# A change to a kernel

A Trainium2 kernel in raw Bass. Each change is traced through the code before it is run; then its result is given, and at the end why.

## The inputs

From the reference program:

~~~python
kernel_name = 'mk_perceiver_d1_seqx_r4_c18f9a'
~~~

The reference program's inputs, by name, type and shape:

~~~text
x: float32 [32, 64, 256]
ctx_1024: float32 [32, 1601, 256]
L0_xattn_W_Q: float32 [256, 256]
L0_xattn_b_Q: float32 [256]
L0_xattn_W_K: float32 [256, 256]
L0_xattn_b_K: float32 [256]
L0_xattn_W_V: float32 [256, 256]
L0_xattn_b_V: float32 [256]
L0_xattn_W_O: float32 [256, 256]
L0_xattn_b_O: float32 [256]
L0_attn_Win: float32 [256, 1024]
L0_attn_bin: float32 [1024]
L0_attn_Wx: float32 [512, 48]
L0_attn_bx: float32 [48]
L0_attn_Wdt: float32 [16, 512]
L0_attn_bdt: float32 [512]
L0_attn_A_log: float32 [512, 16]
L0_attn_Dp: float32 [512]
L0_attn_Wout: float32 [512, 256]
L0_attn_bout: float32 [256]
L0_ffn_router_w: float32 [8, 256]
L0_ffn_router_b: float32 [8]
L0_ffn_w1: float32 [8, 1024, 256]
L0_ffn_b1: float32 [8, 1024]
L0_ffn_w2: float32 [8, 256, 1024]
L0_ffn_b2: float32 [8, 256]
~~~

## The kernel

This version passes the check below. Parts that the changes do not touch are left out, as marked.

~~~python
import concourse.bass as bass
from concourse import mybir
from contextlib import ExitStack
F32 = mybir.dt.float32
F32R = mybir.dt.float32r
ACT = mybir.ActivationFunctionType
ALU = mybir.AluOpType
AX = mybir.AxisListType.X
P = 128
BATCH, LATENTS, DIM = 32, 64, 256
KEYS = 1601
TOK = BATCH * LATENTS
TT = TOK // P
# ... lines 14 to 19 stand in the diff
KI = INNER // P
EXPERTS, FF = 8, 1024
KF = FF // P
CHUNKS = [(0, 512), (512, 512), (1024, 512), (1536, KEYS - 1536)]
TILES = [(s, min(P, KEYS - s)) for s in range(0, KEYS, P)]
NT = len(TILES)
KEYS_EVEN = KEYS + KEYS % 2
VW = HD + 1
class Names:
    pass
def even(n):
    return n + n % 2
def column_tiles(v):
    return v.rearrange("(m p) -> p m", p=P)
def normalize_and_transpose(nc, tag, x_tok, xn, xn_T, ident, clear=None, load=None):
    with ExitStack() as ctx:
        stats = ctx.enter_context(nc.sbuf_tensor(f"{tag}_stats", [P, TT, 6], F32))
        mean_var = ctx.enter_context(nc.sbuf_tensor(f"{tag}_mean_var", [P, TT, 2], F32))
        rstd = ctx.enter_context(nc.sbuf_tensor(f"{tag}_rstd", [P, TT], F32))
        banks = [ctx.enter_context(nc.psum_tensor(f"{tag}_T{i}", [P, BANK], F32)) for i in range(8)]
        stats_ready = ctx.enter_context(nc.semaphore(f"{tag}_stats_ready"))
        var_ready = ctx.enter_context(nc.semaphore(f"{tag}_var_ready"))
        rooted = ctx.enter_context(nc.semaphore(f"{tag}_rooted"))
        inverted = ctx.enter_context(nc.semaphore(f"{tag}_inverted"))
        normed = ctx.enter_context(nc.semaphore(f"{tag}_normed"))
        transposed = ctx.enter_context(nc.semaphore(f"{tag}_transposed"))
        block = ctx.enter_context(nc.Block())
        GROUPS = 4
        GT = TT // GROUPS
        if load is not None:
# ... lines 50 to 52 left out
        if clear is not None:
# ... lines 54 to 57 left out
        def _(dve):
            def statistics(g):
# ... lines 60 to 65 left out
                nc.vector.tensor_scalar(rstd[:, g * GT:(g + 1) * GT], mean_var[:, g * GT:(g + 1) * GT, 1], EPS, None,
                                        ALU.add).then_inc(var_ready, 1)
            def normalize(g):
# ... lines 69 to 72 left out
                for t in range(g * GT, (g + 1) * GT):
                    nc.vector.tensor_scalar(xn[:, t, :], x_tok[:, t, :], mean_var[:, t, 0:1], rstd[:, t:t + 1],
                                            ALU.subtract, ALU.mult).then_inc(normed, 1)
            for g in range(GROUPS):
# ... lines 77 to 79 left out
            normalize(GROUPS - 1)
        @block.tensor
        def _(pe):
            for g in range(GROUPS):
                pe.wait_ge(normed, (g + 1) * GT)
                for k in range(KD):
                    for j in range(GT):
                        last = nc.tensor.transpose(banks[g * KD + k][:, j * P:(j + 1) * P],
                                                   xn[:, g * GT + j, k * P:(k + 1) * P], ident[:, :])
                    last.then_inc(transposed, 1)
        @block.scalar
        def _(act):
# ... lines 92 to 94 left out
            def copy(g):
                for k in range(KD):
                    act.wait_ge(transposed, g * KD + k + 1)
                    nc.scalar.copy(xn_T[:, k, g * BANK:(g + 1) * BANK], banks[g * KD + k][:, :])
            for g in range(GROUPS):
# ... lines 100 to 102 left out
            copy(GROUPS - 2)
            copy(GROUPS - 1)
def load_constants(nc, d, s):
    with ExitStack() as ctx:
        loaded = ctx.enter_context(nc.semaphore("constants_loaded"))
        filled = ctx.enter_context(nc.semaphore("constants_filled"))
# ... lines 109 to 114 left out
        def _(pool):
            nc.gpsimd.memset(s.ident[:, :], 0.0).then_inc(filled, 1)
            pool.wait_ge(filled, 1)
            nc.gpsimd.affine_select(out=s.ident[:, :], in_=s.ident[:, :], compare_op=ALU.not_equal, fill=1.0,
                                    base=0, pattern=[[-1, P]], channel_multiplier=1).then_inc(filled, 1)
def project_queries(nc, d, s, xn_T):
    with ExitStack() as ctx:
        wq = ctx.enter_context(nc.sbuf_tensor("wq", [P, KD, DIM], F32))
# ... lines 123 to 128 stand in the diff
        hi_made = ctx.enter_context(nc.semaphore("weights_hi_made"))
        projected = ctx.enter_context(nc.semaphore("q_projected"))
        copied = ctx.enter_context(nc.semaphore("q_copied"))
        block = ctx.enter_context(nc.Block())
        @block.sync
        def _(sp):
            for dst, src in ((wq, d.W_Q), (wk, d.W_K), (wv, d.W_V)):
                sp.dma_start(dst[:, :, :], src.rearrange("(k p) n -> p k n", p=P)).then_inc(loaded, 16)
            sp.dma_start(bq[:, :], column_tiles(d.b_Q), allow_slow_non_contiguous=True).then_inc(loaded, 16)
# ... lines 138 to 151 stand in the diff
            dve.wait_ge(loaded, 80)
            nc.vector.tensor_copy(s.wk_hi[:, :, :], wk[:, :, :]).then_inc(hi_made, 1)
            nc.vector.tensor_copy(s.wv_hi[:, :, :], wv[:, :, :]).then_inc(hi_made, 1)
            dve.wait_ge(hi_made, 2)
            for lo, whole, hi in ((s.wk_lo, wk, s.wk_hi), (s.wv_lo, wv, s.wv_hi)):
                nc.vector.tensor_tensor(lo[:, :, :], whole[:, :, :], hi[:, :, :].bitcast(F32), ALU.subtract) \
# ... lines 158 to 163 stand in the diff
            n = 0
# ... lines 165 to 171 stand in the diff
                                                start=(k == 0), stop=(k == KD - 1))
                    last.then_inc(projected, 1)
                    n += 1
        @block.scalar
        def _(act):
            n = 0
# ... lines 178 to 185 stand in the diff
for c in range(len(CHUNKS)):
    for unit in [("k", m, c) for m in range(KD)] + [("v", j) for j in (2 * c, 2 * c + 1) if 2 * j < NT]:
        UNITS += [unit] + waiting[:2]
        waiting = waiting[2:]
    UNITS += waiting
    waiting = [("max", pair, c) for pair in range(HEADS // 2)]
UNITS += waiting
UNITS += [("row", m) for m in range(KD)]
WORK_BANKS = 3
NU = len(UNITS)
UNITS += [None] * (-NU % WORK_BANKS)
# ... lines 197 to 204 left out
STORE_CREDIT = 16
def attention(nc, d, s, batches=BATCH):
    with ExitStack() as ctx:
        def sb(name, shape, dt=F32):
            return ctx.enter_context(nc.sbuf_tensor(name, shape, dt))
        def sem(name):
# ... lines 211 to 221 stand in the diff
        probs = [sb(f"probs{i}", [P, HEADS * LATENTS]) for i in range(2)]
        mixed = [sb(f"mixed{i}", [P, 4 * LATENTS]) for i in range(2)]
        work = [ctx.enter_context(nc.psum_tensor(f"work{i}", [P, BANK], F32)) for i in range(WORK_BANKS)]
        scores = [ctx.enter_context(nc.psum_tensor(f"scores{i}", [P, KD * BANK], F32)) for i in range(2)]
        acc = ctx.enter_context(nc.psum_tensor("acc", [P, BANK], F32))
        ctx_loaded = [sem(f"ctx_loaded{i}") for i in range(2)]
# ... lines 228 to 230 left out
        key_hi_done = sem("key_hi_done")
        unit_evacuated = sem("unit_evacuated")
        values_copied = sem("values_copied")
        maxima_done = sem("maxima_done")
        q_masked = sem("q_masked")
# ... lines 236 to 243 left out
        NC = len(CHUNKS)
        n_v = sum(u is not None and u[0] == "v" for u in UNITS)
        pairs = (batches - 1) // 2
        def wait_evacuated(engine, b, u):
            of_engine = [i for i in range(NU) if (UNITS[i][0] == "v") == (UNITS[u][0] == "v")]
            engine.wait_ge(values_copied if UNITS[u][0] == "v" else unit_evacuated,
                           b * len(of_engine) + of_engine.index(u) + 1)
        @block.sync
        def _(sp):
            def load(b):
                for c, (start, size) in enumerate(CHUNKS):
                    g = b * NC + c
                    if not isinstance(b, int) or g >= 2:
                        sp.wait_ge(lo_split, g - 1)
                    sp.dma_start(s.ctx_whole[c % 2][:, :, 0:size],
                                 d.ctx_T[bass.ds(b, 1), :, start:start + size]
                                 .rearrange("a (k p) s -> p (a k) s", p=P)).then_inc(ctx_loaded[c % 2], 16)
            load(0)
            with sp.Fori(1, batches) as b:
                load(b)
        @block.gpsimd
        def _(pool):
            def mask_queries(b, par, tokens):
# ... lines 267 to 280 stand in the diff
                n = even(CHUNKS[c][1])
                pool.wait_ge(hi_split, b * NC + c + 1)
# ... lines 283 to 289 stand in the diff
                    for c in range(2):
                        split(b + 1, c)
            split(0, 0)
            split(0, 1)
            prepare(0, 0)
            if pairs:
# ... lines 296 to 300 left out
        def _(dve):
            def split(b, c):
                g = b * NC + c
                n = even(CHUNKS[c][1])
                dve.wait_ge(ctx_loaded[c % 2], (b * (NC // 2) + c // 2 + 1) * 16)
# ... lines 306 to 309 left out
                    .then_inc(hi_split, 1)
            def unit(b, par, u):
                kind = UNITS[u][0]
                dve.wait_ge(unit_done, b * NU + u + 1)
                bank = work[u % WORK_BANKS]
                if kind == "k":
# ... lines 316 to 325 stand in the diff
                        .then_inc(unit_evacuated, 1)
                    if u == SPREAD - 1:
                        wait_evacuated(dve, b, u)
                        nc.vector.tensor_reduce(neg_max[par][:, :], max_part[par][:, :, :], AX, ALU.max, negate=True) \
                            .then_inc(maxima_done, 1)
                else:
                    nc.vector.tensor_copy(max_all[par][:, UNITS[u][1], :], bank[:, :]).then_inc(unit_evacuated, 1)
            def prepare(b, par, units, more):
                for u in units:
                    if UNITS[u][0] != "v":
                        unit(b, par, u)
                    if u in LAST_OF_CHUNK:
                        c = LAST_OF_CHUNK.index(u) + 2
                        if c < NC:
                            split(b, c)
                        elif more:
                            split(b + 1, c - NC)
            def shift(b, par, t):
                n = b * NT + t
                rows = TILES[t][1]
                bank = scores[(par * NT + t) % 2][0:rows, :]
                dve.wait_ge(scores_ready, n + 1)
                nc.vector.tensor_tensor(bank, bank, max_all[par][0:rows, :, :].rearrange("p m n -> p (m n)"),
                                        ALU.add).then_inc(scores_shifted, 1)
# ... lines 350 to 367 left out
            attend(batches - 1, 1, False)
        @block.scalar
        def _(act):
            def unit(b, par, u):
                if UNITS[u][0] == "k":
                    _, m, c = UNITS[u]
# ... lines 374 to 381 stand in the diff
                    rows = TILES[2 * j][1]
                    act.wait_ge(unit_done, b * NU + u + 1)
                    nc.scalar.copy(
                        s.values[par][0:rows, 2 * j:2 * j + tiles, :, 0:HD],
                        work[u % WORK_BANKS][0:rows, 0:tiles * DIM].rearrange("p (t h e) -> p t h e", t=tiles, h=HEADS)) \
                        .then_inc(values_copied, 1)
            def attend(b, par, ahead):
                for t in range(NT):
                    n = b * NT + t
                    slot = (par * NT + t) % 2
                    rows = TILES[t][1]
                    act.wait_ge(scores_shifted, n + 1)
                    act.wait_ge(probs_used, n + 1)
                    nc.scalar.activation(probs[slot][0:rows, :], scores[slot][0:rows, :], ACT.Exp,
                                         scale=1.0 / HD ** 0.5).then_inc(exp_done, 1)
# ... lines 397 to 404 left out
                act.dma_start(d.mixed[bass.ds(b, 1), :, :].rearrange("a p n -> p a n"),
# ... lines 406 to 421 left out
        def _(pe):
            def unit(b, par, u):
                if UNITS[u] is None:
                    return
                kind = UNITS[u][0]
                bank = work[u % WORK_BANKS]
                if not isinstance(b, int) or b * NU + u - WORK_BANKS >= 0:
                    if u >= WORK_BANKS:
                        wait_evacuated(pe, b, u - WORK_BANKS)
                    else:
                        wait_evacuated(pe, b - 1, min(u + len(UNITS) - WORK_BANKS, NU - 1))
                if kind == "k":
                    _, m, c = UNITS[u]
                    n = even(CHUNKS[c][1])
                    if m == 0:
                        pe.wait_ge(lo_split, b * NC + c + 1)
                    cols = slice(m * P, (m + 1) * P)
                    parts = [(w, x, k) for w, x in ((s.wk_hi, ctx_hi), (s.wk_hi, ctx_lo), (s.wk_lo, ctx_hi))
                             for k in range(KD)]
                    for i, (w, x, k) in enumerate(parts):
                        last = nc.tensor.matmul(bank[:, 0:n], w[:, k, cols], x[c % 2][:, k, 0:n],
                                                start=(i == 0), stop=(i == len(parts) - 1))
                elif kind == "v":
                    j = UNITS[u][1]
                    c = j // 2
                    for i, t in enumerate(range(2 * j, min(2 * j + 2, NT))):
                        start, rows = TILES[t]
                        at = start - CHUNKS[c][0]
                        parts = [(x, w, k) for k in range(KD)
                                 for x, w in ((ctx_hi, s.wv_hi), (ctx_hi, s.wv_lo), (ctx_lo, s.wv_hi))]
                        for n, (x, w, k) in enumerate(parts):
                            last = nc.tensor.matmul(bank[0:rows, i * DIM:(i + 1) * DIM],
                                                    x[c % 2][:, k, at:at + rows], w[:, k, :],
                                                    start=(n == 0), stop=(n == len(parts) - 1))
                elif kind == "max":
                    _, pair, c = UNITS[u]
                    start, size = CHUNKS[c]
# ... lines 459 to 467 stand in the diff
                    for j in range(4):
                        last = nc.tensor.matmul(bank[:, j * P:(j + 1) * P],
                                                neg_max[par][:, 4 * m + j:4 * m + j + 1].to_broadcast([P, P]),
                                                s.ident[:, :], start=True, stop=True)
                last.then_inc(unit_done, 1)
            def score(b, par, t, m):
                start, rows = TILES[t]
                bank = scores[(par * NT + t) % 2]
                if m == 0:
# ... lines 477 to 487 stand in the diff
                rows = TILES[t][1]
                if half == 0:
                    pe.wait_ge(exp_done, b * NT + t + 1 + CREDIT)
                if half == 0 and t == 0:
                    pe.wait_ge(acc_copied, b + 1)
                    wait_evacuated(pe, b, max(u for u in range(NU) if UNITS[u][0] == "v"))
                p = probs[(par * NT + t) % 2]
                for g in range(2 * half, 2 * half + 2):
                    for j in range(4):
                        h = 4 * g + j
                        last = nc.tensor.matmul(
                            acc[32 * j:32 * j + VW, par * DIM + g * LATENTS:par * DIM + (g + 1) * LATENTS],
                            s.values[par][0:rows, t, h, :], p[0:rows, h * LATENTS:(h + 1) * LATENTS],
                            start=(t == 0 and g == 0), stop=(t == NT - 1), skip_group_check=True)
                if half == 1:
                    last.then_inc(probs_used, 1)
# ... lines 504 to 522 left out
                with pe.Fori(0, pairs) as i:
                    attend(i * 2, 0, True)
                    attend(i * 2 + 1, 1, True)
            attend(batches - 2, 0, True)
            attend(batches - 1, 1, False)
def attention_memory(nc, ctx):
# ... lines 529 to 535 stand in the diff
    s.values = [sb(f"values{i}", [P, NT, HEADS, VW]) for i in range(2)]
    return s
def attention_output(nc, d, s):
    with ExitStack() as ctx:
        def sb(name, shape, dt=F32):
            return ctx.enter_context(nc.sbuf_tensor(name, shape, dt))
        def sem(name):
            return ctx.enter_context(nc.semaphore(name))
        G = HEADS // 4
        PAIR = P // LATENTS
        CB = BANK // LATENTS
        CT = BANK // P
        mixed = sb("mixed_b", [P, BATCH, G, LATENTS])
        mixed_T = sb("mixed_T", [P, G, TOK])
        row_of = sb("row_of", [P, P, 32])
        inverse = sb("inverse", [P, G * LATENTS])
# ... lines 552 to 554 left out
        spread = [ctx.enter_context(nc.psum_tensor(f"o_spread{i}", [P, PAIR, G * LATENTS], F32)) for i in range(4)]
        outs = [ctx.enter_context(nc.psum_tensor(f"o_outs{i}", [P, BANK], F32)) for i in range(4)]
        loaded, cleared, sums_loaded = sem("o_loaded"), sem("o_cleared"), sem("o_sums_loaded")
        mixed_loaded = [sem(f"mixed_loaded{c}") for c in range(TOK // BANK)]
# ... lines 559 to 561 left out
        projected, added, bias_added = sem("o_projected"), sem("o_added"), sem("o_bias_added")
        block = ctx.enter_context(nc.Block())
        NCH = TOK // BANK
        @block.sync
        def _(sp):
            sp.dma_start(inverse[:, :], d.mixed.rearrange("b (j i) n -> b j i n", i=32)[:, :, HD, :]
                         .rearrange("b j n -> (b j) n")).then_inc(sums_loaded, 16)
            for c in range(NCH):
                batches = slice(c * CB, (c + 1) * CB)
# ... lines 571 to 573 left out
        def _(act):
            act.dma_start(bo[:, :], d.b_O.rearrange("(a n) -> a n", a=1).to_broadcast([P, DIM])).then_inc(loaded, 16)
            act.wait_ge(cleared, 2)
            for j in range(4):
                rows = slice(32 * j, 32 * j + HD)
                act.dma_start(wo[rows, :, :], d.W_O.rearrange("(g c e) n -> c e g n", c=4, e=HD)[j]) \
                    .then_inc(loaded, 16)
                act.dma_start(bv[rows, :], d.b_V.rearrange("(g c e) -> c e g", c=4, e=HD)[j],
                              allow_slow_non_contiguous=True).then_inc(loaded, 16)
            act.wait_ge(loaded, 16 * 9)
            for c in range(NCH):
                act.wait_ge(divided, CT * (c + 1))
                for g in range(G):
                    part = mixed_T[:, g, c * BANK:(c + 1) * BANK]
                    nc.scalar.activation(part, part, ACT.Identity, bias=bv[:, g:g + 1]).then_inc(biased, 1)
        @block.gpsimd
        def _(pool):
# ... lines 591 to 594 left out
            nc.gpsimd.affine_select(out=row_of[:, :, :], in_=row_of[:, :, :], compare_op=ALU.not_equal, fill=1.0,
# ... lines 596 to 602 left out
        def _(pe):
            def spread_inverses(c):
                for t in range(CT * c, CT * (c + 1)):
                    if t >= 4:
                        pe.wait_ge(divided, t - 3)
                    for i in range(PAIR):
                        b = PAIR * t + i
                        last = nc.tensor.matmul(spread[t % 4][:, i, :],
                                                row_of[:, 4 * b:4 * b + 4, :].rearrange("p j i -> p (j i)"), inverse[:, :], start=True, stop=True)
                    last.then_inc(spread_done, 1)
            def project(c):
                pe.wait_ge(biased, G * (c + 1))
                for t in range(CT * c, CT * (c + 1)):
                    if t >= 4:
                        pe.wait_ge(added, t - 3)
                    for g in range(G):
                        last = nc.tensor.matmul(outs[t % 4][:, 0:DIM], mixed_T[:, g, t * P:(t + 1) * P],
                                                wo[:, g, :], start=(g == 0), stop=(g == G - 1))
                    last.then_inc(projected, 1)
# ... lines 622 to 630 left out
        def _(dve):
# ... lines 632 to 640 left out
            def add(c):
                for t in range(CT * c, CT * (c + 1)):
                    dve.wait_ge(projected, t + 1)
# ... lines 644 to 654 left out
BC_COLS = 96
NCH = TOK // BANK
def ssm_weights(nc, ctx, s):
    def sb(name, shape):
        return ctx.enter_context(nc.sbuf_tensor(name, shape, F32))
# ... lines 660 to 662 left out
    s.ssm_loaded = ctx.enter_context(nc.semaphore("ssm_loaded"))
    s.ssm_cleared = ctx.enter_context(nc.semaphore("ssm_cleared"))
# ... lines 665 to 682 left out
def ssm_projections(nc, d, s, xn_T):
    with ExitStack() as ctx:
        def sb(name, shape, dt=F32):
            return ctx.enter_context(nc.sbuf_tensor(name, shape, dt))
        def sem(name):
            return ctx.enter_context(nc.semaphore(name))
        BANKS, RING = 8, 6
# ... lines 690 to 695 left out
        banks = [ctx.enter_context(nc.psum_tensor(f"s_bank{i}", [P, BANK], F32)) for i in range(BANKS)]
# ... lines 697 to 720 left out
        def _(pool):
            def lose(n):
                m, cols = piece(n)
                pool.wait_ge(rounded, n + 1)
                nc.gpsimd.tensor_tensor(lost[n % RING][:, :], s.delta[:, m, cols], lost[n % RING][:, :],
                                        ALU.subtract).then_inc(lost_ready, 1)
# ... lines 727 to 735 left out
        def _(pe):
            def bank(n):
# ... lines 738 to 747 left out
            def from_tokens(n, m, cols):
                out = bank(n)
                for k in range(KD):
                    last = nc.tensor.matmul(out[:, :], s.win[:, k, m * P:(m + 1) * P], xn_T[:, k, cols],
                                            start=(k == 0), stop=(k == KD - 1))
                last.then_inc(filled, 1)
            for n in range(PIECES):
                from_tokens(n, *piece(n))
            for c in range(NCH):
# ... lines 757 to 759 left out
                for k in range(KI):
                    last = nc.tensor.matmul(out[0:BC_COLS, :], s.wx[:, k, :], s.xs[:, k, cols],
                                            start=(k == 0), stop=(k == KI - 1))
                last.then_inc(filled, 1)
# ... lines 764 to 773 left out
        def _(act):
# ... lines 775 to 779 left out
            for c in range(NCH):
                act.wait_ge(filled, XP + c + 1)
                nc.scalar.activation(xp[:, c * BANK:(c + 1) * BANK], banks[(XP + c) % BANKS][0:BC_COLS, :],
                                     ACT.Identity, bias=s.bx[:, 0:1]).then_inc(xp_done, 1)
            nc.scalar.activation(s.a[:, :, :], s.a[:, :, :], ACT.Exp)
            def raw(n):
                m, cols = piece(n)
                act.wait_ge(filled, DT + n + 1)
                nc.scalar.activation(s.dtx[:, m, cols], banks[(DT + n) % BANKS][:, :], ACT.Identity,
                                     bias=s.bdt[:, m:m + 1]).then_inc(dt_raw, 1)
# ... lines 790 to 797 left out
            for n in range(PIECES):
# ... lines 799 to 802 left out
                nc.scalar.activation(log[n % RING][:, :], s.delta[:, m, cols], ACT.Ln, bias=1.0).then_inc(dt_log, 1)
            for n in range(PIECES):
# ... lines 805 to 808 left out
                nc.scalar.activation(z[n % 2][:, :], banks[(Z + n) % BANKS][:, :], ACT.Silu,
                                     bias=s.bin[:, KI + m:KI + m + 1]).then_inc(z_done, 1)
        @block.vector
        def _(dve):
# ... lines 813 to 825 left out
            for n in range(PIECES):
# ... lines 827 to 829 left out
                nc.vector.scalar_tensor_tensor(l, v, 0.0, l, ALU.max, ALU.add).then_inc(clamped, 1)
# ... lines 831 to 835 left out
                nc.vector.tensor_tensor(delta, l, lost[n % RING][:, :], ALU.add).then_inc(dt_done, 1)
def ssm_scan(nc, d, s):
    with ExitStack() as ctx:
        def sb(name, shape, dt=F32):
            return ctx.enter_context(nc.sbuf_tensor(name, shape, dt))
        def sem(name):
            return ctx.enter_context(nc.semaphore(name))
# ... lines 843 to 888 left out
        def _(act):
            act.wait_ge(a_signed, 1)
            act.wait_ge(da_cut, KI)
            for half in range(HALVES):
                def decay(n, par, r):
                    for k in range(KI):
                        at_least(act, h_done, r + k + 1 - KI)
                        nc.scalar.activation(by_batch(da[k][:, :])[:, :, 1:],
                                             by_batch(s.delta[:, k, half * HALF:(half + 1) * HALF])[:, :, 1:],
                                             ACT.Exp, scale=s.a[:, k, bass.ds(n, 1)]).then_inc(da_done, 1)
                each_state(act, half, decay)
        @block.gpsimd
        def _(pool):
            for i in range(KI):
                nc.gpsimd.memset(by_batch(da[i][:, :])[:, :, 0:1], 0.0).then_inc(da_cut, 1)
            for half in range(HALVES):
                def terms(n, par, r):
                    pool.wait_ge(bc_loaded[par], loads(half, n, par))
# ... lines 907 to 912 left out
        def _(dve):
            def scan(r, k):
# ... lines 915 to 917 left out
                nc.vector.tensor_tensor_scan(h[k][:, :], da[k][:, :], dbx[k][:, :], 0.0,
                                             ALU.mult, ALU.add).then_inc(h_done, 1)
            def times_c(half, n, par, r, k):
                if k == 0:
                    dve.wait_ge(bc_loaded[par], loads(half, n, par))
# ... lines 923 to 928 left out
            for half in range(HALVES):
# ... lines 930 to 938 left out
                for k in range(KI):
# ... lines 940 to 942 left out
                    dve.wait_ge(summed, (half + 1) * STEPS - KI + k + 1)
                    nc.vector.scalar_tensor_tensor(yk, s.xs[:, k, cols], s.dp[:, k:k + 1], y[k][:, :],
                                                   ALU.mult, ALU.add).then_inc(y_added, 1)
# ... lines 946 to 949 left out
        def _(pe):
            for half in range(HALVES):
                def add_up(n, par, r):
                    for k in range(KI):
                        pe.wait_ge(hc_done, r + k + 1)
                        if half > 0 and isinstance(n, int) and n == 0:
                            pe.wait_ge(y_added, (half - 1) * KI + k + 1)
                        for c in range(HALF // BANK):
                            cols = slice(c * BANK, (c + 1) * BANK)
                            last = nc.tensor.matmul(y[k][:, cols], s.ident[:, :], hc[k % 2][:, cols],
                                                    start=(isinstance(n, int) and n == 0),
                                                    stop=(isinstance(n, int) and n == STATE - 1))
                        last.then_inc(summed, 1)
# ... lines 963 to 967 left out
def at_least(engine, semaphore, value):
    if not isinstance(value, int) or value > 0:
        engine.wait_ge(semaphore, value)
def ssm_output(nc, s):
    with ExitStack() as ctx:
        banks = [ctx.enter_context(nc.psum_tensor(f"out_bank{i}", [P, BANK], F32)) for i in range(4)]
        projected = ctx.enter_context(nc.semaphore("out_projected"))
        added = ctx.enter_context(nc.semaphore("out_added"))
        bias_added = ctx.enter_context(nc.semaphore("out_bias_added"))
# ... lines 977 to 983 left out
        def _(pe):
            for t in range(TT):
                if t >= 4:
                    pe.wait_ge(added, t - 3)
                for k in range(KI):
                    last = nc.tensor.matmul(banks[t % 4][:, 0:DIM], s.y[:, k, t * P:(t + 1) * P], s.wout[:, k, :],
                                            start=(k == 0), stop=(k == KI - 1))
                last.then_inc(projected, 1)
        @block.vector
        def _(dve):
            for t in range(TT):
                dve.wait_ge(bias_added, t + 1)
                dve.wait_ge(projected, t + 1)
                nc.vector.tensor_tensor(s.x_tok[:, t, :], s.x_tok[:, t, :], banks[t % 4][:, 0:DIM], ALU.add) \
                    .then_inc(added, 1)
SLOTS = 256
BLOCKS = (2 * TOK + EXPERTS * (SLOTS - 1)) // SLOTS
ST = SLOTS // P
MAX_NB = TOK // SLOTS
U32 = mybir.dt.uint32
def route(nc, d, s, xn, xn_T):
    with ExitStack() as ctx:
        def sb(name, shape, dt=F32):
            return ctx.enter_context(nc.sbuf_tensor(name, shape, dt))
        def sem(name):
            return ctx.enter_context(nc.semaphore(name))
        E = EXPERTS
# ... lines 1011 to 1013 left out
        earlier = sb("earlier", [P, P])
# ... lines 1015 to 1021 left out
        before = sb("before", [P, TT, E, E])
# ... lines 1023 to 1037 left out
        bank = ctx.enter_context(nc.psum_tensor("r_bank", [P, TT * E], F32))
# ... lines 1039 to 1054 left out
        def _(sp):
            sp.dma_start(rw[:, :, :], d.router_w_T.rearrange("(k p) e -> p k e", p=P)).then_inc(loaded, 16)
            sp.dma_start(rb[:, :], d.router_b.rearrange("(a e) -> a e", a=1).to_broadcast([P, E])).then_inc(loaded, 16)
# ... lines 1058 to 1084 left out
        def _(pe):
            pe.wait_ge(loaded, 32)
            for t in range(TT):
                for k in range(KD):
                    last = nc.tensor.matmul(bank[:, t * E:(t + 1) * E], xn_T[:, k, t * P:(t + 1) * P], rw[:, k, :],
                                            start=(k == 0), stop=(k == KD - 1))
            last.then_inc(routed, 1)
# ... lines 1092 to 1101 left out
        def _(dve):
# ... lines 1103 to 1121 left out
            nc.vector.tensor_tensor(coef[:, :, :], L, over(top[:, :], te), ALU.subtract).then_inc(shifted, 1)
# ... lines 1123 to 1164 left out
def experts(nc, d, s):
    with ExitStack() as ctx:
        def sb(name, shape, dt=F32):
            return ctx.enter_context(nc.sbuf_tensor(name, shape, dt))
# ... lines 1169 to 1181 left out
        rows = [sb(f"rows{i}", [P, ST, DIM]) for i in range(2)]
# ... lines 1183 to 1188 left out
        up = [ctx.enter_context(nc.psum_tensor(f"up{i}", [P, BANK], F32)) for i in range(QUARTERS)]
        turned = ctx.enter_context(nc.psum_tensor("turned", [P, BANK], F32))
        down = [ctx.enter_context(nc.psum_tensor(f"down{i}", [P, BANK], F32)) for i in range(ST)]
# ... lines 1192 to 1276 left out
        def _(act):
# ... lines 1278 to 1284 left out
            def compute(j, par, more):
                act.wait_ge(b1_chosen, j + 1)
                for f in range(KF):
# ... lines 1288 to 1290 left out
                    nc.scalar.activation(hidden[:, f, :], up[q][:, i * SLOTS:(i + 1) * SLOTS], ACT.Gelu,
                                         bias=b1[par][:, f:f + 1]).then_inc(gelu_done, 1)
# ... lines 1293 to 1302 left out
        def _(pe):
            def turn(j, par):
                pe.wait_ge(rows_loaded[par], (j - par) * 8 + 16)
                at_least(pe, x_split, j)
                for k in range(KD):
                    for t in range(ST):
                        last = nc.tensor.transpose(turned[:, (k * ST + t) * P:(k * ST + t + 1) * P],
                                                   rows[par][:, t, k * P:(k + 1) * P], s.ident[:, :])
                last.then_inc(rows_turned, 1)
            def compute(j, par, more):
                pe.wait_ge(w1_split, j + 1)
                pe.wait_ge(x_split, j + 1)
                for f in range(KF):
# ... lines 1316 to 1321 left out
                    for n, (w, x, k) in enumerate(parts):
                        last = nc.tensor.matmul(up[q][:, i * SLOTS:(i + 1) * SLOTS], w[par][:, k, cols], x[par][:, k, :],
# ... lines 1324 to 1330 left out
                for f in range(KF):
# ... lines 1332 to 1334 left out
                    for t in range(ST):
                        for n, (h, w) in enumerate(((h_hi, w2_hi), (h_hi, w2_lo), (h_lo, w2_hi))):
                            last = nc.tensor.matmul(down[t][:, 0:DIM], h[:, f, t * P:(t + 1) * P], w[par][:, f, :],
# ... lines 1338 to 1342 left out
def combine(nc, d, s):
    with ExitStack() as ctx:
# ... lines 1345 to 1347 left out
        added = ctx.enter_context(nc.semaphore("c_added"))
# ... lines 1349 to 1373 left out
def perceiver(nc, d):
    with ExitStack() as ctx:
        x_tok = ctx.enter_context(nc.sbuf_tensor("x_tok", [P, TT, DIM], F32))
        ident = ctx.enter_context(nc.sbuf_tensor("ident", [P, P], F32))
        with ExitStack() as inner:
# ... lines 1379 to 1381 left out
            with ExitStack() as first:
                xn_T = first.enter_context(nc.sbuf_tensor("xn_T1", [P, KD, TOK], F32))
# ... lines 1384 to 1390 left out
        with ExitStack() as inner:
            def sb(name, shape):
                return inner.enter_context(nc.sbuf_tensor(name, shape, F32))
            s.a, s.dp = sb("a", [P, KI, STATE]), sb("dp", [P, KI])
            s.xs, s.delta, s.dtx = sb("xs", [P, KI, TOK]), sb("delta", [P, KI, TOK]), sb("dtx", [P, KI, TOK])
            with ExitStack() as first:
                ssm_weights(nc, first, s)
                xn_T = first.enter_context(nc.sbuf_tensor("xn_T2", [P, KD, TOK], F32))
# ... lines 1399 to 1405 left out
            s.wout = inner.enter_context(nc.sbuf_tensor("wout", [P, KI, DIM], F32))
# ... lines 1407 to 1409 left out
        with ExitStack() as inner:
# ... lines 1411 to 1413 left out
            with ExitStack() as first:
                xn = first.enter_context(nc.sbuf_tensor("xn3", [P, TT, DIM], F32))
                xn_T = first.enter_context(nc.sbuf_tensor("xn_T3", [P, KD, TOK], F32))
# ... lines 1417 to 1434 left out
def build(nc, shapes):
    def array(name):
        return nc.dram_tensor(f"in_{name}", shapes[name], F32, kind="ExternalInput").ap()
# ... lines 1438 to 1449 left out
    d.rows = nc.dram_tensor("scratch_rows", (BLOCKS * SLOTS, DIM), F32).ap()
# ... lines 1451 to 1461 left out
~~~

## The check

Each version is built for the chip and then run in the instruction-level simulator with its race detector on. The run must end, and the outputs must be finite and agree with the reference within bounds. A version can fail by a data race, a semaphore race, a deadlock, NaN or inf, wrong values, a read of memory that it has not written, or a refusal by the build. The simulator fills memory that was never written with NaN and refuses most reads of bytes that still belong to an earlier tile.

## Change 1, to the kernel above

~~~diff
--- before.py
+++ after.py
@@ -14,6 +14,13 @@
 KD = DIM // P
 HEADS, HD = 16, 16
 HPM = P // HD
+GROUPS, HPG = HEADS // 4, 4
+SIDE = HPG * HD
+GCOLS = HPG * LATENTS
+def sides(g):
+    natural = slice((g % 2) * SIDE, (g % 2 + 1) * SIDE)
+    other = slice((1 - g % 2) * SIDE, (2 - g % 2) * SIDE)
+    return natural, other
 BANK = 512
 EPS = 1e-5
 INNER, STATE, RANK = 512, 16, 16
@@ -123,6 +130,7 @@
         wk = ctx.enter_context(nc.sbuf_tensor("wk", [P, KD, DIM], F32))
         wv = ctx.enter_context(nc.sbuf_tensor("wv", [P, KD, DIM], F32))
         bq = ctx.enter_context(nc.sbuf_tensor("bq", [P, KD], F32))
+        tile_mask = ctx.enter_context(nc.sbuf_tensor("tile_mask", [P, HPM], F32))
         banks = [ctx.enter_context(nc.psum_tensor(f"q_bank{i}", [P, BANK], F32)) for i in range(4)]
         loaded = ctx.enter_context(nc.semaphore("q_loaded"))
         mask_made = ctx.enter_context(nc.semaphore("mask_made"))
@@ -138,14 +146,17 @@
             sp.dma_start(s.bk[:, :], column_tiles(d.b_K), allow_slow_non_contiguous=True).then_inc(loaded, 16)
         @block.gpsimd
         def _(pool):
-            nc.gpsimd.memset(s.head_mask[:, :], 1.0).then_inc(mask_made, 1)
+            nc.gpsimd.memset(tile_mask[:, :], 1.0).then_inc(mask_made, 1)
             pool.wait_ge(mask_made, 1)
-            nc.gpsimd.affine_select(out=s.head_mask[:, :], in_=s.head_mask[:, :], compare_op=ALU.is_ge,
+            nc.gpsimd.affine_select(out=tile_mask[:, :], in_=tile_mask[:, :], compare_op=ALU.is_ge,
                                     fill=0.0, base=0, pattern=[[-HD, HPM]], channel_multiplier=1) \
                 .then_inc(mask_made, 1)
             pool.wait_ge(mask_made, 2)
-            nc.gpsimd.affine_select(out=s.head_mask[:, :], in_=s.head_mask[:, :], compare_op=ALU.is_ge,
+            nc.gpsimd.affine_select(out=tile_mask[:, :], in_=tile_mask[:, :], compare_op=ALU.is_ge,
                                     fill=0.0, base=HD - 1, pattern=[[HD, HPM]], channel_multiplier=-1) \
+                .then_inc(mask_made, 1)
+            pool.wait_ge(mask_made, 3)
+            nc.gpsimd.tensor_tensor(s.head_mask[:, :], tile_mask[:, 0:HPG], tile_mask[:, HPG:HPM], ALU.add) \
                 .then_inc(mask_made, 1)
         @block.vector
         def _(dve):
@@ -158,6 +169,15 @@
                     .then_inc(hi_made, 1)
             for v in s.values:
                 nc.vector.memset(v[:, :, :, HD:VW], 1.0)
+            n = 0
+            for m in range(KD):
+                for c in range(TOK // BANK):
+                    for g in (2 * m, 2 * m + 1):
+                        natural, other = sides(g)
+                        n += 1
+                        dve.wait_ge(copied, n)
+                        nc.vector.tensor_copy(s.queries[other, g, c * BANK:(c + 1) * BANK],
+                                              s.queries[natural, g, c * BANK:(c + 1) * BANK])
         @block.tensor
         def _(pe):
             pe.wait_ge(loaded, 80)
@@ -165,7 +185,7 @@
             for m in range(KD):
                 for c in range(TOK // BANK):
                     if n >= 4:
-                        pe.wait_ge(copied, n - 3)
+                        pe.wait_ge(copied, 2 * (n - 3))
                     for k in range(KD):
                         last = nc.tensor.matmul(banks[n % 4][:, :], wq[:, k, m * P:(m + 1) * P],
                                                 xn_T[:, k, c * BANK:(c + 1) * BANK],
@@ -178,8 +198,10 @@
             for m in range(KD):
                 for c in range(TOK // BANK):
                     act.wait_ge(projected, n + 1)
-                    nc.scalar.activation(s.q_T[:, m, c * BANK:(c + 1) * BANK], banks[n % 4][:, :], ACT.Identity,
-                                         bias=bq[:, m:m + 1]).then_inc(copied, 1)
+                    for g in (2 * m, 2 * m + 1):
+                        natural, other = sides(g)
+                        nc.scalar.activation(s.queries[natural, g, c * BANK:(c + 1) * BANK], banks[n % 4][natural, :],
+                                             ACT.Identity, bias=bq[natural, m:m + 1]).then_inc(copied, 1)
                     n += 1
 UNITS = []
 waiting = []
@@ -211,11 +233,10 @@
             return ctx.enter_context(nc.semaphore(name))
         ctx_hi = [sb(f"ctx_hi{i}", [P, KD, BANK], F32R) for i in range(2)]
         ctx_lo = [sb(f"ctx_lo{i}", [P, KD, BANK], F32R) for i in range(2)]
-        k_hi = [sb(f"k_hi{i}", [P, KD, KEYS_EVEN], F32R) for i in range(2)]
-        k_lo = [sb(f"k_lo{i}", [P, KD, KEYS_EVEN], F32R) for i in range(2)]
-        q_whole = sb("q_whole", [P, KD, HPM * LATENTS])
-        q_hi = [sb(f"q_hi{i}", [P, KD, HPM * LATENTS], F32R) for i in range(2)]
-        q_lo = [sb(f"q_lo{i}", [P, KD, HPM * LATENTS], F32R) for i in range(2)]
+        keys = [sb(f"keys{i}", [P, GROUPS, KEYS_EVEN], F32R) for i in range(2)]
+        q_whole = sb("q_whole", [P, GROUPS, GCOLS])
+        q_hi = [sb(f"q_hi{i}", [P, GROUPS, GCOLS], F32R) for i in range(2)]
+        q_lo = [sb(f"q_lo{i}", [P, GROUPS, GCOLS], F32R) for i in range(2)]
         max_part = [sb(f"max_part{i}", [P, HEADS // 2, len(CHUNKS)]) for i in range(2)]
         neg_max = [sb(f"neg_max{i}", [P, HEADS // 2]) for i in range(2)]
         max_all = [sb(f"max_all{i}", [P, KD, BANK]) for i in range(2)]
@@ -267,14 +288,16 @@
                 if not isinstance(b, int) or b >= 1:
                     pool.wait_ge(probs_used, (b - 1) * NT + CREDIT)
                     pool.wait_ge(q_split, b)
-                for m in range(KD):
-                    q = tokens[:, m, :].rearrange("p (a l) -> p a l", a=1).to_broadcast([P, HPM, LATENTS])
-                    mask = s.head_mask[:, :].rearrange("p (h a) -> p h a", a=1).to_broadcast([P, HPM, LATENTS])
-                    nc.gpsimd.tensor_tensor(q_whole[:, m, :].rearrange("p (h l) -> p h l", h=HPM), q, mask,
+                for half in range(2):
+                    two = slice(2 * half, 2 * half + 2)
+                    shape = [P, 2, HPG, LATENTS]
+                    q = tokens[:, two, :].rearrange("p g (a l) -> p g a l", a=1).to_broadcast(shape)
+                    mask = s.head_mask[:, :].rearrange("p (b h a) -> p b h a", b=1, a=1).to_broadcast(shape)
+                    nc.gpsimd.tensor_tensor(q_whole[:, two, :].rearrange("p g (h l) -> p g h l", h=HPG), q, mask,
                                             ALU.mult).then_inc(q_masked, 1)
-                    nc.gpsimd.tensor_tensor(q_hi[par][:, m, :].rearrange("p (h l) -> p h l", h=HPM), q, mask,
+                    nc.gpsimd.tensor_tensor(q_hi[par][:, two, :].rearrange("p g (h l) -> p g h l", h=HPG), q, mask,
                                             ALU.mult).then_inc(q_masked, 1)
-                pool.wait_ge(q_masked, (b + 1) * 2 * KD)
+                pool.wait_ge(q_masked, (b + 1) * 4)
                 nc.gpsimd.tensor_tensor(q_lo[par][:, :, :], q_whole[:, :, :], q_hi[par][:, :, :].bitcast(F32),
                                         ALU.subtract).then_inc(q_split, 1)
             def split(b, c):
@@ -283,7 +306,7 @@
                 nc.gpsimd.tensor_tensor(ctx_lo[c % 2][:, :, 0:n], s.ctx_whole[c % 2][:, :, 0:n],
                                         ctx_hi[c % 2][:, :, 0:n].bitcast(F32), ALU.subtract).then_inc(lo_split, 1)
             def prepare(b, par, more=True):
-                mask_queries(b, par, s.q_T[:, :, bass.ds(b * LATENTS, LATENTS)])
+                mask_queries(b, par, s.queries[:, :, bass.ds(b * LATENTS, LATENTS)])
                 for c in range(2, NC):
                     split(b, c)
                 if more:
@@ -316,10 +339,14 @@
                     _, m, c = UNITS[u]
                     start, size = CHUNKS[c]
                     n = even(size)
-                    dve.wait_ge(key_hi_done, b * KD * NC + c * KD + m + 1)
-                    nc.vector.scalar_tensor_tensor(k_lo[par][:, m, start:start + n], bank[:, 0:n], s.bk[:, m:m + 1],
-                                                   k_hi[par][:, m, start:start + n].bitcast(F32),
-                                                   ALU.add, ALU.subtract).then_inc(unit_evacuated, 1)
+                    for g in (2 * m, 2 * m + 1):
+                        natural, other = sides(g)
+                        dve.wait_ge(key_hi_done, b * GROUPS * NC + c * GROUPS + g + 1)
+                        low = nc.vector.scalar_tensor_tensor(
+                            keys[par][other, g, start:start + n], bank[natural, 0:n], s.bk[natural, m:m + 1],
+                            keys[par][natural, g, start:start + n].bitcast(F32), ALU.add, ALU.subtract)
+                        if g % 2 == 1:
+                            low.then_inc(unit_evacuated, 1)
                 elif kind == "max":
                     _, pair, c = UNITS[u]
                     nc.vector.reduce_max(max_part[par][:, pair, c:c + 1], bank[:, 0:CHUNKS[c][1]], AX) \
@@ -374,8 +401,10 @@
                     start, size = CHUNKS[c]
                     n = even(size)
                     act.wait_ge(unit_done, b * NU + u + 1)
-                    nc.scalar.activation(k_hi[par][:, m, start:start + n], work[u % WORK_BANKS][:, 0:n],
-                                         ACT.Identity, bias=s.bk[:, m:m + 1]).then_inc(key_hi_done, 1)
+                    for g in (2 * m, 2 * m + 1):
+                        natural, other = sides(g)
+                        nc.scalar.activation(keys[par][natural, g, start:start + n], work[u % WORK_BANKS][natural, 0:n],
+                                             ACT.Identity, bias=s.bk[natural, m:m + 1]).then_inc(key_hi_done, 1)
                 elif UNITS[u][0] == "v":
                     j = UNITS[u][1]
                     tiles = min(2, NT - 2 * j)
@@ -459,9 +488,9 @@
                     if pair == 0:
                         pe.wait_ge(q_split, b + 1)
                         wait_evacuated(pe, b, UNITS.index(("k", KD - 1, c)))
-                    m, at = pair // 4, (pair % 4) * P
-                    last = nc.tensor.matmul(bank[:, 0:even(size)], q_hi[par][:, m, at:at + P],
-                                            k_hi[par][:, m, start:start + even(size)], start=True, stop=True)
+                    g, at = pair // 2, (pair % 2) * P
+                    last = nc.tensor.matmul(bank[:, 0:even(size)], q_hi[par][:, g, at:at + P],
+                                            keys[par][:, g, start:start + even(size)], start=True, stop=True)
                 else:
                     m = UNITS[u][1]
                     pe.wait_ge(maxima_done, b + 1)
@@ -477,11 +506,11 @@
                     pe.wait_ge(exp_done, b * NT + t + 1)
                     if t == 0:
                         wait_evacuated(pe, b, UNITS.index(("k", KD - 1, NC - 1)))
-                cols = slice(m * BANK, (m + 1) * BANK)
-                keys = slice(start, start + rows)
-                for i, (k, q) in enumerate(((k_hi, q_hi), (k_hi, q_lo), (k_lo, q_hi))):
-                    last = nc.tensor.matmul(bank[0:rows, cols], k[par][:, m, keys], q[par][:, m, :],
-                                            start=(i == 0), stop=(i == 2))
+                for g in (2 * m, 2 * m + 1):
+                    for q in (q_hi, q_lo):
+                        last = nc.tensor.matmul(bank[0:rows, g * GCOLS:(g + 1) * GCOLS],
+                                                keys[par][:, g, start:start + rows], q[par][:, g, :],
+                                                start=(q is q_hi), stop=(q is q_lo))
                 if m == KD - 1:
                     last.then_inc(scores_ready, 1)
             def mix(b, par, t, half):
@@ -529,7 +558,7 @@
     def sb(name, shape, dt=F32):
         return ctx.enter_context(nc.sbuf_tensor(name, shape, dt))
     s = Names()
-    s.q_T, s.head_mask, s.bk = sb("q_T", [P, KD, TOK]), sb("head_mask", [P, HPM]), sb("bk", [P, KD])
+    s.queries, s.head_mask, s.bk = sb("queries", [P, GROUPS, TOK]), sb("head_mask", [P, HPG]), sb("bk", [P, KD])
     s.wk_hi, s.wk_lo = sb("wk_hi", [P, KD, DIM], F32R), sb("wk_lo", [P, KD, DIM], F32R)
     s.wv_hi, s.wv_lo = sb("wv_hi", [P, KD, DIM], F32R), sb("wv_lo", [P, KD, DIM], F32R)
     s.ctx_whole = [sb(f"ctx_whole{i}", [P, KD, BANK]) for i in range(2)]
~~~

### Trace

1. The hunks in order.
 - Constants: GROUPS=4, HPG=4, SIDE=64, GCOLS=256, and `sides(g)`.
 - `project_queries`: new `tile_mask` [128,8]; `mask_made` goes from 3 to 4 increments; `head_mask` is a sum of two halves.
 - DVE gains 16 copies inside `s.queries`, gated by `copied`.
 - PE waits `copied` at `2 * (n - 3)`; ACT writes two halves per bank.
 - `attention`: `keys` replaces `k_hi`/`k_lo`; the q buffers become [P,4,256].
 - Pool masks two groups per instruction; `q_masked` count is 4 per batch.
 - DVE and ACT "k" units are split by group; `key_hi_done` is counted by group.
 - PE "max" and `score` use `keys`.
 - `attention_memory`: `queries` [P,4,2048], `head_mask` [P,4].

2. `sides`: g=0 gives natural 0:64, other 64:128; g=1 gives natural 64:128, other 0:64; g=2 and g=3 repeat these. Group g holds heads 4g..4g+3, and with m=g//2 these are rows 64*(g%2).. of column tile m. That is exactly the natural side.

3. Does the folded mask pick the right head on both sides? `tile_mask[p,h]` is 1 where 16h <= p <= 16h+15. Adding columns 0:4 and 4:8 gives 1 where (p//16)%4 == h. For p=20, h=1; for p=84, 84//16=5, h=1. Both sides carry the same head at the same offset, so one mask serves every group. The add waits `mask_made` 3, which only the three earlier Pool instructions can supply. `tile_mask` is written by the memset first.

4. Projection counts. ACT runs m, c, g and increments `copied` once per half: 2*4*2=16. DVE uses the same order with n=1..16, so at n=1 the natural rows of g=0, c=0 exist, and at n=16 those of g=3, c=3. PE at n=4 waits 2, both halves of bank 0; at n=7 it waits 8, both halves of the fourth bank. No bank is overwritten early. DVE reaches these copies after `hi_made` work gated by loads alone, and neither ACT nor PE waits for it, so no cycle forms.

5. Are the copies legal with input at partition 64 and output at 0? Each is a 64-partition fp32 SBUF copy, starting on a quadrant boundary. The Trainium skill's VectorE page tracks the input and output start quadrants separately, which treats such operands as valid. Destination and source are disjoint partitions. The last copies carry no increment; the neighbouring `memset` of `s.values` also has none and is consumed after the same block, so the block end is the ordering both use.

6. Query masking. `tokens[:, two, :]` broadcasts to [128,2,4,64]: free dims (2 groups), (step 0, 4), (step 1, 64). The mask has (step 0, 2), (step 1, 4), (step 0, 64). The output is 2 by 4 by 64. Each has three free dims, within an operand's step/count pairs. All operands are SBUF, so Pool may use them. Two halves times two products is 4 increments; `(b + 1) * 4` equals the old `(b+1)*2*KD`. All 256 columns of all four groups are written before `q_lo`. The guards `probs_used` and `q_split` are kept.

7. Key production. For unit k, m, c, ACT increments `key_hi_done` for g=2m and 2m+1. The total per batch is 4*4=16=GROUPS*NC. DVE waits `b*16 + c*4 + g + 1`: first 1, then 2; a middle trip b=1,c=2,m=1 waits 27 and 28; the last of a batch is c=3,g=3, 16(b+1). Units are emitted with c outer and m inner, so ACT reaches these in the same order.

8. Could DVE and ACT collide in PSUM? After the even group's increment, DVE reads bank partitions 0:64 while ACT reads 64:128. The Trainium skill's PSUM page says different quadrants of one bank may be accessed together and measures it clean. For the odd group DVE waits for ACT's second half, so both are then on distinct times for quadrants 2 and 3. ACT's next unit waits for its own `unit_done`, and PE refills a work bank only after `wait_evacuated` for the unit that used it before. In `keys`, DVE writes 64:128 of group 0 while ACT writes 64:128 of group 1, at different columns. No bytes overlap.

9. Only the odd DVE instruction increments `unit_evacuated`. Is the even one covered when PE refills the bank or reads the low half? The VectorE queue is strict FIFO per the skill, and the next DVE instruction follows the pipeline drain of the first, so the odd completion follows the even completion. PE needs both ACT reads too; DVE's wait on the odd `key_hi_done` supplies them transitively. This closes with a small dependence on how the detector treats same-engine completion.

10. DVE operands: the PSUM input and `s.bk[natural]` and `keys[natural]` share a start partition; one tensor input is PSUM, one SBUF. The output is shifted by 64 partitions as in step 5. Result: (bank + bias) - hi, stored on the other side. Columns: the last chunk writes 1536:1602, matching KEYS_EVEN=1602.

11. PE reads. "max" waits evacuation of ("k", 1, c), which now covers hi and lo for all groups with that c. Pair 0 to 7 gives g=pair//2, at 0 or 128: heads 2*pair and 2*pair+1, as before. `score` sums hi*q_hi + lo*q_hi, then hi*q_lo + lo*q_lo: the old three products plus a tiny one. Output columns g*256 + 64h equal the old m*512 + 64h. Groups 2m and 2m+1 share bank m, but the first is finished before the second's `start` clears bits, and nothing accumulates on it later. `start=(q is q_hi)` compares list objects, so it is true first and false second.

12. Reuse of `keys[par]` two batches later: ACT and DVE write after `unit_done` of batch b+2, under the same PE order as `k_hi`/`k_lo`. The new reader of lo, "max", precedes those scores. The local name `keys` in `score` is gone, so the closure list is used.

13. Space: `keys` is 51264 bytes per partition, the same as before; q buffers are unchanged; `queries` adds 16384. Printed tensors in attention: 106880 plus 77464 for memory plus 16896 outer, 201240 against about 212,800. Margin about 11,600. Lines 1379 to 1381 are left out and could hold another tensor; nothing printed shows one.

14. Forecast: no printed line shows a fault. The riskiest new access is DVE's read of half a bank beside ACT's read of the other half; the quadrant split and the per-group `key_hi_done` wait close it. The remaining doubts are the unseen allocation and bank-granular checking.

Verdict before the run: it passes the check (chance of passing: 82 in 100).

### Result

The version passed the check.

## Why change 1 passed

A near version failed with a data race:

~~~text
PsumBankConflict: PSUM bank conflict (core 0): Activation READ(q_bank0) and the earlier DVE READ(q_bank0) both use PSUM bank 0, partitions 0-31, and nothing orders them: the earlier instruction is DVE instruction #63 and engine Activation is only synchronized with DVE instructions through #56.
[cut]
~~~

From that version to this one:

~~~diff
--- before.py
+++ after.py
@@ -138,5 +138,4 @@
         projected = ctx.enter_context(nc.semaphore("q_projected"))
         copied = ctx.enter_context(nc.semaphore("q_copied"))
-        mirrored = ctx.enter_context(nc.semaphore("q_mirrored"))
         block = ctx.enter_context(nc.Block())
         @block.sync
@@ -174,10 +173,10 @@
             for m in range(KD):
                 for c in range(TOK // BANK):
-                    dve.wait_ge(projected, n + 1)
                     for g in (2 * m, 2 * m + 1):
                         natural, other = sides(g)
-                        nc.vector.tensor_scalar(s.queries[other, g, c * BANK:(c + 1) * BANK], banks[n % 4][natural, :],
-                                                bq[natural, m:m + 1], None, ALU.add).then_inc(mirrored, 1)
-                    n += 1
+                        n += 1
+                        dve.wait_ge(copied, n)
+                        nc.vector.tensor_copy(s.queries[other, g, c * BANK:(c + 1) * BANK],
+                                              s.queries[natural, g, c * BANK:(c + 1) * BANK])
         @block.tensor
         def _(pe):
@@ -188,5 +187,4 @@
                     if n >= 4:
                         pe.wait_ge(copied, 2 * (n - 3))
-                        pe.wait_ge(mirrored, 2 * (n - 3))
                     for k in range(KD):
                         last = nc.tensor.matmul(banks[n % 4][:, :], wq[:, k, m * P:(m + 1) * P],
~~~

The place most easily broken is the new mirroring in `project_queries`. Both halves of `s.queries` need the projected rows, and a second engine reading `q_bank` would meet ACT there. Here DVE never touches a `q_bank`. It runs `dve.wait_ge(copied, n)` and copies `s.queries[natural, ...]` to `s.queries[other, ...]` in SBUF. ACT makes 16 `copied` increments in the same m, c, g order, so increment n is the half that copy n reads.

The near version let DVE wait only for `projected` and read `banks[n % 4][natural, :]`, while ACT read the same partitions after the same wait. The message names exactly this: an ACT read and the earlier DVE read #63 of `q_bank0`, partitions 0-31, unordered. Which trip it was is not printed. The rule, in the message and on the Trainium skill's PSUM page, is that two engines may not use one bank and quadrant unordered, reads included. By that page the near version would be at risk on the chip too; not run.

In `attention` DVE and ACT still share work banks. `dve.wait_ge(key_hi_done, ...)` per group puts each DVE read after ACT's read of that half, and ACT's other half lies in other quadrants. A refill waits for `unit_evacuated`.

The trace in hindsight. The forecast was right. Step 4 recounted the `copied` values (16 in all, PE waits 2 at n=4 and 8 at n=7), and step 8 closed the shared work banks. Step 4 used the wait only for data and bank refill; it did not ask whether DVE and ACT might share a `q_bank`, the hazard that the near version ran into.

Step 9 leaned on the pipeline drain, which the VectorE page does not make a general fence. Firmer is that page's model of held instructions: the odd group's PSUM input starts in quadrant 2 after one in quadrant 0, so it starts once the even one has finished. Step 13 left an unseen allocation open; the pass settles the fit, and step 8's split for the checker.

To carry over. When a change gives a second engine the result of a matmul, check whether it reads the PSUM bank or the first engine's SBUF copy. Two readers of one bank and quadrant that wait only for the matmul are a conflict, though neither writes.
